# A change to a kernel

A Trainium2 kernel in raw Bass for eight cores. Each change is traced through the code before it is run; then its result is given, and at the end why.

## The inputs

From the reference program:

~~~python
kernel_name = 'mk_xattn_seq_d2_seqx_r8_c8a5bd'
~~~

The reference program's inputs, by name, type and shape, before any split over the cores:

~~~text
x: float32 [16, 56, 128]
ctx_768: float32 [16, 1500, 96]
mask_BxS_bf0: bool [16, 56]
mask_BxS2_bf0: bool [16, 1500]
L0_xattn_ln1_g: float32 [128]
L0_xattn_ln1_b: float32 [128]
L0_xattn_ln2_g: float32 [128]
L0_xattn_ln2_b: float32 [128]
L0_xattn_ln3_g: float32 [128]
L0_xattn_ln3_b: float32 [128]
L0_xattn_sa_wq: float32 [128, 1024]
L0_xattn_sa_wk: float32 [128, 1024]
L0_xattn_sa_wv: float32 [128, 1024]
L0_xattn_sa_wo: float32 [1024, 128]
L0_xattn_sa_bo: float32 [128]
L0_xattn_ca_wq: float32 [128, 1024]
L0_xattn_ca_wk: float32 [96, 1024]
L0_xattn_ca_wv: float32 [96, 1024]
L0_xattn_ca_wo: float32 [1024, 128]
L0_xattn_ca_bo: float32 [128]
L0_xattn_ff_w1: float32 [128, 1024]
L0_xattn_ff_b1: float32 [1024]
L0_xattn_ff_w2: float32 [512, 128]
L0_xattn_ff_b2: float32 [128]
L1_xattn_ln1_w: float32 [128]
L1_xattn_ln1_b: float32 [128]
L1_xattn_qkv_w: float32 [128, 384]
L1_xattn_qkv_b: float32 [384]
L1_xattn_proj_w: float32 [128, 128]
L1_xattn_proj_b: float32 [128]
L1_xattn_ln2_w: float32 [128]
L1_xattn_ln2_b: float32 [128]
L1_xattn_q_w: float32 [128, 128]
L1_xattn_q_b: float32 [128]
L1_xattn_k_w: float32 [96, 128]
L1_xattn_k_b: float32 [128]
L1_xattn_v_w: float32 [96, 128]
L1_xattn_v_b: float32 [128]
L1_xattn_out_w: float32 [128, 128]
L1_xattn_out_b: float32 [128]
L1_xattn_ln3_w: float32 [128]
L1_xattn_ln3_b: float32 [128]
L1_xattn_mlp1_w: float32 [128, 512]
L1_xattn_mlp1_b: float32 [512]
L1_xattn_mlp2_w: float32 [512, 128]
L1_xattn_mlp2_b: float32 [128]
~~~

## The kernel

This version passes the check below. Parts that the changes do not touch are left out, as marked.

~~~python
from contextlib import ExitStack
import numpy as np
import concourse.bass as bass
from concourse import mybir
F32 = mybir.dt.float32
F32R = mybir.dt.float32r
U8 = mybir.dt.uint8
ALU = mybir.AluOpType
ACT = mybir.ActivationFunctionType
AX = mybir.AxisListType
CORES = 8
B, S, T = 2, 56, 1500
D, C, H = 128, 96, 16
DH0, DH1 = 64, 8
PAIRS = H // 2
SLOT = 64
FF = 512
FB = FF // D
HS = PAIRS * S
UNITS = 2 * B
KP = 125
NC = T // KP
BLK = 500
KPAD, WPAD = 128, 112
NB = T // BLK
PB = BLK // KP
# ... lines 27 to 31 left out
ONE, QKB, MASK = 96, 97, 98
CA = MASK + 1
# ... lines 34 to 36 left out
MAX_AT = {12: (1, 1, 1, 1, 2, 1, 1, 2, 1, 1, 0, 0), 9: (1, 1, 1, 1, 1, 1, 1, 1, 1, 0, 0, 0)}
LN_CLOCK, PAIR_CLOCK = 8, 2
AHEAD = 3
LAG = 3
DEPTH = LAG + 1
PAIR_LAG, PAIR_DEPTH = 2, 6
GH_COLS = 32
SPARE = 4
BY_POOL = (1, 3, 5, 7, 9)
NEG_AT, ROW_AT, SHIFT_AT = 9, 10, 11
OUT_AT = 3
HEADS_AT = (NC * B + 4, NC * B + 5)
PICKS_AT, LAST_PICKS_AT = NC * B + 10, NC * (B + 1) + 8
# ... lines 50 to 58 stand in the diff
PICK_BANKS = (5, 0)
TURN_BANKS = (5, 5, 2, 4)
# ... lines 61 to 81 left out
COLW = sum(k for _, k in COLS)
FULL = (("qkv_w", 3 * D), ("proj_w", D), ("out_w", D), ("hmask", H), ("hmask2", PAIRS), ("causal", S),
        ("v_pick", 5 * 2 * (DH1 + 1)), ("q_w", 2 * D), ("kwT", 2 * (QKB + 1)))
FULL_AT = tuple((name, sum(k for _, k in FULL[:i]), k) for i, (name, k) in enumerate(FULL))
FULL_WIDTH = sum(k for _, k in FULL)
ROWS = ["L0_xattn_sa_bo", "L0_xattn_ca_bo", "L0_xattn_ff_b2", "L1_xattn_proj_b", "L1_xattn_out_b",
        "L1_xattn_mlp2_b"]
def program(nc, a, out):
# ... lines 90 to 96 left out
    def sem(name):
        name = run_of(name)[0]
        if name not in sems:
            sems[name] = ctx.enter_context(nc.semaphore(name.replace(".", "_")))
        return sems[name]
    def upto(name, value):
        shared, run = run_of(name)
        stage, _, what = shared.partition(".")
        return sem(name), value + run * FIRST.get(stage, {}).get(what, 1)
    with ctx:
        def sb(name, shape, dt=F32):
            return ctx.enter_context(nc.sbuf_tensor(name, shape, dt))
        ps = ctx.enter_context(nc.psum_tensor("ps", [128, 8, 512], F32))
        ident = sb("ident", [128, 128])
        cols, rows = sb("cols", [128, COLW]), sb("rows", [128, len(ROWS), D])
# ... lines 112 to 116 left out
        var, rstd = sb("var", [128, 1]), sb("rstd", [128, 1])
        norm, hT = sb("norm", [128, D]), sb("hT", [D, 128])
# ... lines 119 to 125 stand in the diff
        v_pick = in_full["v_pick"].rearrange("p (m d) -> p m d", m=SPARE + 1)
# ... lines 127 to 133 stand in the diff
        aT = qT
        k_bd = sb("k_bd", [128, B, PAIRS, 2, S])
        v_bd1 = sb("v_bd1", [128, B, PAIRS, 2, DH1])
        probs = sb("probs", [128, H, SLOT])
        pT_s = sb("pT_s", [128, PAIRS, 128])
        heads = sb("heads", [128, H, DH0])
        heads1 = sb("heads1", [128, H, DH1])
# ... lines 141 to 152 stand in the diff
        q_hi = sb("q_hi", [CA, UNITS, PAIRS, S], F32R)
        q_lo = sb("q_lo", [CA, UNITS, PAIRS, S], F32R)
        pmax, nmax = sb("pmax", [128, B, BATCH_TILES, NB + 1]), sb("nmax", [128, B, BATCH_TILES])
# ... lines 156 to 162 left out
        idle = sb("idle", [128, 128])
        warm = sb("warm", [128, 1])
        with ExitStack() as start:
            def early(name, shape, dt=F32):
                return start.enter_context(nc.sbuf_tensor(name, shape, dt))
# ... lines 168 to 170 left out
            sa_wo, ca_wkT = early("sa_wo", [128, PAIRS, D]), early("ca_wkT", [128, PAIRS, C])
            v_bd = early("v_bd", [128, B, PAIRS, 2, DH0])
# ... lines 173 to 178 stand in the diff
        for name, k in COLS:
            col[name] = cols[:, at:at + k]
            at += k
        def v(i, name, k=0):
            return col[f"L{i}_xattn_{name}"][:, k:k + 1]
        def batch(t, b):
            return t[:, b * SLOT:(b + 1) * SLOT]
        def half(par):
            return slice(par * SLOT, (par + 1) * SLOT)
        def tokens(bank_cols):
            return bank_cols.rearrange("p (n b s) -> p b n s", b=B, s=SLOT)[:, :, :, 0:S]
        def load(sp):
# ... lines 191 to 202 left out
            sp.dma_start(full[:, :], a["full"]).then_inc(sem("layer1_in"), 16)
            sp.dma_start(low_rows[:, :], a["low_rows"]).then_inc(sem("layer1_in"), 16)
# ... lines 205 to 207 left out
            sp.dma_start(vb_bc[:, :], a["vb"].unsqueeze(0).broadcast_to([128, D])).then_inc(sem("layer1_in"), 16)
# ... lines 209 to 211 left out
            sp.dma_start(w2[:, :, :], a["w2"]).then_inc(sem("ff0_in"), 16)
# ... lines 213 to 220 stand in the diff
                pe.matmul(ps[:, bank, 0:128], idle[:, :], idle[:, :], start=True, stop=True)
        def ln_dve(dve, n, g, b_, bank=7, meanwhile=(), src=None):
            tokens_ = x[:, :] if src is None else ps[:, src, 0:D]
            dve.bn_stats(stats[:, :], tokens_).then_inc(sem(n + ".stat"), 1)
            dve.wait_ge(*upto(n + ".stat", 1))
            dve.bn_aggr(mv[:, :], stats[:, :]).then_inc(sem(n + ".mv"), 1)
            dve.wait_ge(*upto(n + ".mv", 1))
# ... lines 228 to 240 stand in the diff
            dve.tensor_scalar(hT[:, :], ps[:, bank, 0:128], g, b_, ALU.mult, ALU.add).then_inc(sem(n + ".hT"), 1)
# ... lines 242 to 245 left out
        def ln_pe(pe, n, bank=7):
            pe.wait_ge(*upto(n + ".norm", 1))
            pe.transpose(ps[:, bank, 0:128], norm[:, :], ident[:, :]).then_inc(sem(n + ".T"), 1)
        def biased_pool(pool, n, row, ln=None):
            if ln is not None:
                pool.wait_ge(*upto("x_copied", ln))
            pool.tensor_tensor(xb[:, :], x[:, :], rows[:, row, :], ALU.add).then_inc(sem(n + ".xb"), 1)
        def residual_pe(pe, n, bank, first):
            pe.wait_ge(*upto(n + ".xb", 1))
            pe.matmul(ps[:, bank, 0:D], ident[:, :], xb[:, :], start=first, stop=False)
# ... lines 256 to 294 left out
        def shifted_dve(dve, n, j, masked):
            dve.wait_ge(*upto(n + ".s", j + 1))
            src = ps[:, 6 + j, 0:HS].rearrange("p (h s) -> p h s", s=S)
# ... lines 298 to 359 left out
        CTX_BANKS = ((6, 7, 0), (1, 3, 4))
# ... lines 361 to 368 left out
        def context_act(act, b, k):
            act.wait_ge(*upto("c_T", NB * b + k + 1))
# ... lines 371 to 377 stand in the diff
            act.copy(cv_hi[b][:, :, :], ctxa[b][0:KP, :, 0:ONE + 1]).then_inc(sem("cv_hi"), 1)
        def rows_lo_pool(pool, b):
            pool.wait_ge(*upto("cv_hi", b + 1))
            pool.tensor_tensor(cv_lo[b][:, :, :], ctxa[b][0:KP, :, 0:ONE + 1], cv_hi[b][:, :, :].bitcast(F32),
                               ALU.subtract).then_inc(sem("cv_lo"), 1)
        def penalty_pool(pool, b):
            pool.wait_ge(*upto("mask_k_in", 16))
            pool.wait_ge(*upto(f"ctx{b}_in", 16))
            pool.tensor_scalar(ctxa[b][0:KP, :, MASK], mask_k[0:KP, b, :], PENALTY, None, ALU.mult).then_inc(sem("pen"), 1)
        def place(u):
            return u % B * 2 + u // B
        def unit(t, u, k):
            return t[0:k, place(u), :, :].rearrange("p h s -> p (h s)")
# ... lines 391 to 404 left out
        def first_maxima_pe(pe, layer, k):
# ... lines 406 to 408 left out
            for i in (2 * k, 2 * k + 1):
                at = i % NB * BLK
                pe.matmul(ps[0:w, FIRST_BANKS[k % 2] + i % 2, 0:BLK], tile(layer, 0, i // NB),
                          c_hi[0][0:(C, CA)[layer], at:at + BLK], start=True, stop=True).then_inc(sem(n + ".piece"), 1)
        def first_maxima_dve(dve, layer):
            n, w = f"ca{layer}", TILE[layer]
            for k in range(MAXIMA // 2):
                bank = FIRST_BANKS[k % 2]
                dve.wait_ge(*upto(n + ".piece", 2 * k + 2))
                at, end = (i + i // NB for i in (2 * k, 2 * k + 1))
# ... lines 419 to 436 left out
        def shift_parts(layer, u):
            w, start = TILE[layer], HS * (u // B) if layer == 0 else 0
            for t in range(start // w, (start + HS - 1) // w + 1):
                low, high = max(t * w, start), min((t + 1) * w, start + HS)
# ... lines 441 to 465 left out
        def scores_first_pe(pe, layer, u, c):
# ... lines 467 to 469 left out
            b, keys = u % B, slice(c * KP, (c + 1) * KP)
# ... lines 471 to 477 stand in the diff
            n, g = f"ca{layer}", NC * u + c
            b, keys = u % B, slice(c * KP, (c + 1) * KP)
            krow, q = ((ONE + 1, q_hi), (CA, q_lo))[layer]
# ... lines 481 to 499 left out
        def values_pe(pe, g):
# ... lines 501 to 510 left out
            high, lows = p_hi[g % DEPTH], p_lo[g % DEPTH]
            dst = ps[0:ONE + 1, 6 + u % 2, 0:HS]
# ... lines 513 to 562 left out
        PICK = 2 * (DH1 + 1)
# ... lines 564 to 574 left out
        def picked_dve(dve, e):
            of = slice(8 * e, 8 * e + 8)
            src = ps[:, PICK_BANKS[e], 0:GH * PICK].rearrange("p (j g d) -> p j g d", j=GH, g=2)
# ... lines 578 to 589 left out
        def headsT_out(copy, eng, j, groups):
            eng.wait_ge(*upto("ca0.oT", j + groups))
            at = 2 * j % 4 * 128
# ... lines 593 to 613 left out
        def headsT1_dve(dve):
            dve.wait_ge(*upto("ca1.oT", 1))
            dve.tensor_copy(aT[:, PAIRS - 1, :], ps[:, 2, 0:128]).then_inc(sem("ca1.aT"), 1)
        def maxima_at(layer, u, c):
            at = MAX_AT[maxima(layer, u)]
            return range(sum(at[:c]), sum(at[:c + 1]))
        def cross_pe(pe, layer):
            n = f"ca{layer}"
            if layer == 0:
                pe.wait_ge(*upto("ca0.qf", UNITS))
            for g in range(NC * UNITS):
                u, c = g // NC, g % NC
# ... lines 626 to 635 stand in the diff
                    pe.wait_ge(*upto(n + ".free", pieces(layer, u + 1)))
# ... lines 637 to 661 left out
                    project_cross0_pe(pe, range(4), 1)
# ... lines 663 to 669 stand in the diff
                value_pair_pe(pe, NC * UNITS - 3)
                value_pair_pe(pe, NC * UNITS - 1)
                keep_clock_pe(pe, 3, 4)
# ... lines 673 to 681 left out
        def first_scores_pe(pe, layer, c):
            n = f"ca{layer}"
            if layer == 0:
# ... lines 685 to 692 stand in the diff
        def cross_act(act, layer):
            scale = (DH0, DH1)[layer] ** -0.5
            for g in range(NC * UNITS):
# ... lines 696 to 701 left out
                if layer == 1 and u == 0 and c - 1 in QUERIES_AT:
                    split_queries1_act(act, B + QUERIES_AT.index(c - 1) // 2, QUERIES_AT.index(c - 1) % 2)
                if layer == 0 and u == B and c == TURNED_AT:
# ... lines 705 to 711 stand in the diff
            for g in range(NC * UNITS):
                u, c = g // NC, g % NC
                if u + 1 < UNITS:
# ... lines 715 to 733 left out
        def cross_pool(pool):
# ... lines 735 to 740 stand in the diff
                mm = pe.matmul(ps[:, 6 + m // 4, (m % 4) * 128:(m % 4 + 1) * 128], ca_wq[:, m * 128:(m + 1) * 128],
# ... lines 742 to 744 left out
        def context_queries0_pe(pe, k):
            if k == 0:
                pe.wait_ge(*upto("ca_wk_in", 16))
            if k in (1, 2):
                pe.wait_ge(*upto("c_lo", NB + k + 1))
# ... lines 750 to 756 left out
        def first_maxima0_pe(pe):
# ... lines 758 to 760 left out
            for k in range(MAXIMA // 2):
# ... lines 762 to 770 left out
                if k >= 4:
                    pe.wait_ge(*upto("ca0.qf", UNITS))
# ... lines 773 to 776 left out
        def query1_pe(pe):
            for e in range(2):
                mm = pe.matmul(ps[:, 7, e * 128:(e + 1) * 128], q_w[:, e, :], hT[:, :], start=True, stop=True)
# ... lines 780 to 785 stand in the diff
                                     ).then_inc(sem("ca1.qk"), 1)
# ... lines 787 to 801 left out
        def low_query1_pool(pool, u):
            pool.wait_ge(*upto("ca1.qk", u + 1))
            pool.wait_ge(*upto("ca1.qm", u + 1))
# ... lines 805 to 808 left out
        def context_queries1_pe(pe, u, lo):
# ... lines 810 to 813 left out
            if u >= B:
# ... lines 815 to 821 stand in the diff
        def split_queries1_act(act, u, lo):
            act.wait_ge(*upto("ca1.c_lo" if lo else "ca1.qc", u + 1))
# ... lines 824 to 905 stand in the diff
            b, k = i // NB, i % NB
            act.wait_ge(*upto("vals.T", i + 1))
            dst = vals[:, b, PB * k:PB * (k + 1), :, :].rearrange("p c g d -> p (c g) d")
            src = ps[0:KP, VALUE_BANKS[i], :].rearrange("p (n d) -> p n d", d=GH_COLS)
            act.copy(dst[:, :, 0:GH_COLS - 1], src[:, :, 0:GH_COLS - 1]).then_inc(sem("vals.most"), 1)
            act.copy(dst[:, :, GH_COLS], src[:, :, GH_COLS - 1]).then_inc(sem("vals.done"), 1)
        def values_rest_pool(pool):
            pool.wait_ge(*upto("ca0.qc", UNITS))
            flat = vals[:, :, :, :, :].rearrange("p b c g d -> p (b c g) d")
            pool.memset(flat[:, :, GH_COLS + 1:2 * GH_COLS], 0.0).then_inc(sem("vals.ones"), 1)
            pool.memset(flat[:, :, GH_COLS - 1], 1.0).then_inc(sem("vals.ones"), 1)
        def query_blocks0(eng, copy, j, par, signal):
            eng.wait_ge(*upto("ca0.q", j + 1))
            src = ps[half(par), 6 + j, :].rearrange("p (m b s) -> p m b s", b=B, s=SLOT)[:, :, :, 0:S]
# ... lines 920 to 922 left out
        def split_queries0_act(act, k):
            act.wait_ge(*upto("ca0.qc", k + 1))
            src = ps[0:C, 2 + k, 0:HS].rearrange("p (h b s) -> p b h s", b=B, s=S)
            act.copy(group(q_hi, k), src).then_inc(sem("ca0.qhi"), 1)
            act.copy(group(q_f, k), src).then_inc(sem("ca0.qf"), 1)
        def split_queries0_pool(pool, k):
            pool.wait_ge(*upto("ca0.qf", k + 1))
            pool.wait_ge(*upto("ca0.qhi", k + 1))
# ... lines 931 to 934 left out
            ins.then_inc(sem("ca0.qlo"), 1)
        def ff_values(m):
            return ps[:, (4, 5, 6, 6)[m], m // 3 * 128:(m // 3 + 1) * 128]
        def ff_pe(pe, layer):
# ... lines 939 to 946 stand in the diff
            for m in range(FB):
                if layer == 0:
                    pe.wait_ge(*upto("ff0.u", m + 1))
# ... lines 950 to 954 left out
            mm.then_inc(sem(n + ".proj"), 1)
# ... lines 956 to 962 left out
        def ff0_dve(dve):
            for m in range(FB):
                dve.wait_ge(*upto("ff0.h", FB + (1, 2, 4, 4)[m]))
                dve.wait_ge(*upto("ff0.g", m + 1))
                dve.scalar_tensor_tensor(gate[:, m, :], ff_values(m), v(0, "ff_b1", m), gate[:, m, :],
# ... lines 968 to 975 stand in the diff
                              pen_s[:, :].unsqueeze(1).broadcast_to([128, 8, S]), start=True, stop=False)
        block = ctx.enter_context(nc.Block())
        scale0, scale1 = DH0 ** -0.5, DH1 ** -0.5
        def qk1_pe(pe):
            pe.wait_ge(*upto("layer1_in", LAYER1))
            pe.matmul(ps[:, 0, 0:128], qkv_w[:, 0:D], hT[:, :], start=True, stop=True).then_inc(sem("sa1.q"), 1)
            pe.matmul(ps[:, 1, 0:128], qkv_w[:, D:2 * D], hT[:, :], start=True, stop=True).then_inc(sem("sa1.k"), 1)
        def q1_act(act):
            act.wait_ge(*upto("sa1.q", 1))
            act.activation(qT[:, 0, :], ps[:, 0, 0:128], ACT.Identity, bias=v(1, "qkv_b", 0)
                           ).then_inc(sem("sa1.q_out"), 1)
        def heads_of(b, j):
            return k_bd[:, b, 4 * j:4 * j + 4, :, :].rearrange("p m r s -> p (m r) s")
        def k1_blocks_dve(dve, j):
            dve.wait_ge(*upto("sa1.k", 1))
            for b in range(B):
                dve.scalar_tensor_tensor(heads_of(b, j),
# ... lines 993 to 995 left out
                                         ALU.add, ALU.mult).then_inc(sem("sa1.kb"), 1)
        def scores1_pe(pe):
            pe.wait_ge(*upto("sa1.q_out", 1))
            for j in range(2):
                pe.wait_ge(*upto("sa1.kb", B * (j + 1)))
                for b in range(B):
                    mm = pe.matmul(ps[half(b), 6 + j, 0:HS], batch(qT[:, 0, :], b),
# ... lines 1003 to 1010 stand in the diff
                    mm = pe.matmul(ps[half(par), 2, b * D:(b + 1) * D], batch(hT, b), qkv_w[:, 2 * D:3 * D],
                                   start=True, stop=True)
            mm.then_inc(sem("sa1.v"), 1)
        def v1_blocks_dve(dve, par):
            dve.wait_ge(*upto("sa1.v", 1))
            dve.wait_ge(*upto("v1_zero", 1))
            bias = vb_bc[half(par), :].rearrange("p (m r d) -> p m r d", r=2, d=DH1)[:, :, par, :]
            src = ps[half(par), 2, 0:B * D].rearrange("p (b m r d) -> p b m r d", b=B, r=2, d=DH1)[:, :, :, par, :]
            dve.tensor_tensor(v_bd1[half(par), :, :, par, :], src,
# ... lines 1020 to 1047 stand in the diff
            pool.tensor_scalar(causal[:, :], causal[:, :], PENALTY, None, ALU.mult).then_inc(sem("pen_s0"), 1)
            pool.wait_ge(*upto("pen_s0", 2))
            pool.tensor_tensor(pen_s[:, :], pen_s[:, :], causal[:, :], ALU.add).then_inc(sem("pen_s"), 1)
        def constants_pool(pool, late):
            if not late:
                pool.memset(idle[:, :], 0.0).then_inc(sem("idle"), 1)
# ... lines 1054 to 1059 left out
            pool.memset(v_bd1[:, :, :, :, :], 0.0).then_inc(sem("v1_zero"), 1)
# ... lines 1061 to 1069 left out
        def _(pool):
# ... lines 1071 to 1086 left out
            values_rest_pool(pool)
            cross_pool(pool)
# ... lines 1089 to 1112 stand in the diff
            ln_pool(pool, "ln5")
            biased_pool(pool, "ff1", 5, 5)
        @block.scalar
        def _(act):
            load_small(act)
            act.wait_ge(*upto("ones", 1))
            act.activation(warm[:, :], ones[:, :], ACT.Exp).then_inc(sem("warm"), 1)
# ... lines 1120 to 1125 stand in the diff
                         ).then_inc(sem("sa0.q_out"), 1)
            act.wait_ge(*upto("k_zero", 1))
            k0_blocks(act, act.copy, 1, 1, "sa0.k_act")
# ... lines 1129 to 1151 left out
            act.wait_ge(*upto("o_ones", 1))
# ... lines 1153 to 1188 stand in the diff
            act.activation(warm[:, :], ones[:, :], ACT.Gelu).then_inc(sem("warm"), 1)
            ff_act(act, 1)
        @block.vector
        def _(dve):
# ... lines 1193 to 1204 left out
            for j in range(2):
                sums_dve(dve, "sa0", j)
            for j in range(2):
                heads0_dve(dve, j)
# ... lines 1209 to 1215 stand in the diff
                query_blocks0(dve, dve.tensor_copy, j, 1, "ca0.q_dve")
# ... lines 1217 to 1221 left out
            dve.wait_ge(*upto("ca0.proj", 1))
            ln_dve(dve, "ln2", v(0, "ln3_g"), v(0, "ln3_b"), 6, src=5)
            ff0_dve(dve)
            dve.wait_ge(*upto("ff0.proj", 1))
# ... lines 1226 to 1229 left out
            shifted_dve(dve, "sa1", 0, True)
# ... lines 1231 to 1241 stand in the diff
            shift_dve(dve, 1, 0)
            cross_dve(dve, 1)
            dve.wait_ge(*upto("ca1.proj", 1))
# ... lines 1245 to 1247 left out
        def _(pe):
# ... lines 1249 to 1269 left out
            pe.wait_ge(*upto("c_lo", 2))
            ln_pe(pe, "ln1")
            pe.wait_ge(*upto("ln1.hT", 1))
# ... lines 1273 to 1312 stand in the diff
            ln_pe(pe, "ln5")
            keep_clock_pe(pe, 6, 1)
            pe.wait_ge(*upto("ln5.hT", 1))
            ff_pe(pe, 1)
def laid_out(inputs):
# ... lines 1318 to 1322 left out
    def of_heads(m, bias):
        m = np.concatenate([m, bias[None]]).reshape(ONE + 1, H, -1)
        return np.concatenate([m, np.tile(np.eye(ONE + 1, dtype=f32)[:, None, ONE:], (1, H, 1))], axis=2)
    def twice(m):
        m = m.reshape(-1, 2, 1, SLOT)
        return np.concatenate([m, m], axis=2).reshape(-1, 2, D)
# ... lines 1329 to 1335 left out
    k_w = np.concatenate([w("L1_xattn_k_w"), np.zeros((1, D), f32), w("L1_xattn_k_b")[None]])
    full = {
        "qkv_w": w("L1_xattn_qkv_w"), "proj_w": w("L1_xattn_proj_w"), "out_w": w("L1_xattn_out_w"),
        "hmask": np.kron(np.eye(H, dtype=f32), np.ones((DH1, 1), f32)),
        "hmask2": np.tile(np.kron(np.eye(PAIRS, dtype=f32), np.ones((DH1, 1), f32)), (2, 1)),
        "causal": np.tile(np.pad(np.triu(np.ones((S, S), f32), 1), ((0, SLOT - S), (0, 0))), (B, 1)),
        "v_pick": pick, "q_w": twice(w("L1_xattn_q_w")),
        "kwT": np.concatenate([k_w.T.reshape(2, SLOT, -1), np.zeros((2, SLOT, QKB + 1), f32)], axis=1
# ... lines 1344 to 1352 stand in the diff
        "cols": np.concatenate([twice(w("L1_xattn_q_b")).reshape(2, D).T if n == "q_b_twice" else w(n).reshape(k, D).T
# ... lines 1354 to 1389 left out
~~~

## The check

Each version is built for the chip and then run in the instruction-level simulator with its race detector on. The run must end, and the outputs must be finite and agree with the reference within bounds. A version can fail by a data race, a semaphore race, a deadlock, NaN or inf, wrong values, a read of memory that it has not written, or a refusal by the build. The simulator fills memory that was never written with NaN and refuses most reads of bytes that still belong to an earlier tile.

## Change 1, to the kernel above

~~~diff
--- before.py
+++ after.py
@@ -50,9 +50,10 @@
 TURN_AT, TURNED_AT = 8, 9
 QUERIES_AT = (4, 6, 8, 10)
 FIRST_BANKS = (0, 6)
-KEY_BANKS = (3, 6, 4, 4, 5, 5, 4, 5, 2, 6, 3, 5)
-KEY_BUFS = 4
-VALUE_BANKS = (7, 3, 1, 4, 3, 5)
+KEY_BANKS = (5, 3, 4, 5, 3, 5)
+BY_DVE = 2
+VALUE_BANKS = (3, 7, 3, 4, 4, 2)
+CONTEXT_AT = ((0,), (1, 2, 3), (4, 5), ())
 GROUPS = 4
 GH = H // GROUPS
 HEADS_BANKS = (5, 7, 0, 1)
@@ -119,7 +120,7 @@
         ca_wo = sb("ca_wo", [128, PAIRS, D])
         ca_wv = sb("ca_wv", [WPAD, H, DH0 + 1])
         w1, w2 = sb("w1", [D, 2 * FF]), sb("w2", [D, FB, D])
-        full, low_rows = sb("full", [128, FULL_WIDTH]), sb("low_rows", [WPAD, 3 * D])
+        full, low_rows = sb("full", [128, FULL_WIDTH]), sb("low_rows", [WPAD, 2 * D])
         in_full = {name: full[:, at:at + k] for name, at, k in FULL_AT}
         qkv_w, proj_w, out_w = in_full["qkv_w"], in_full["proj_w"], in_full["out_w"]
         hmask, hmask2, causal = in_full["hmask"], in_full["hmask2"], in_full["causal"]
@@ -127,7 +128,7 @@
         q_w = in_full["q_w"].rearrange("p (e d) -> p e d", e=2)
         kwT = in_full["kwT"].rearrange("p (e d) -> p e d", e=2)
         v_w = low_rows[0:ONE + 1, 0:D]
-        k_w = low_rows[0:QKB + 1, D:3 * D].rearrange("p (e d) -> p e d", e=2)
+        k_w = low_rows[0:QKB + 1, D:2 * D]
         kwT_r = sb("kwT_r", [D, 2, QKB + 1], F32R)
         m1, m2 = sb("m1", [D, FF]), sb("m2", [D, FB, D])
         qT = sb("qT", [128, PAIRS, 128])
@@ -141,12 +142,12 @@
         hmax, den = sb("hmax", [128, H]), sb("den", [128, H])
         mask_s, mask_k = sb("mask_s", [128, S], U8), sb("mask_k", [KPAD, B, NC], U8)
         pen_s = sb("pen_s", [128, S])
-        k_wr = sb("k_wr", [QKB + 1, 2, 2, D], F32R)
+        k_wr = sb("k_wr", [QKB + 1, 2, D], F32R)
         ctxa = [sb(f"ctxa{b}", [128, NC, CA]) for b in range(B)]
-        k_f = [ctxa[i // 2][:, :, :].rearrange("p n c -> p (n c)")[0:SLOT, i % 2 * BLK:(i % 2 + 1) * BLK]
-               for i in range(KEY_BUFS)]
+        k_f = [ctxa[i // 2][:, :, :].rearrange("p n c -> p (n c)")[:, i % 2 * BLK:(i % 2 + 1) * BLK]
+               for i in range(B * NB - BY_DVE)]
         c_hi = [sb(f"c_hi{b}", [CA, T], F32R) for b in range(B)]
-        c_lo = [sb(f"c_lo{b}", [C, T], F32R) for b in range(B)]
+        c_lo = [sb(f"c_lo{b}", [ONE + 1, T], F32R) for b in range(B)]
         q_bd = sb("q_bd", [128, PAIRS * 2 * B * S])
         q_bd0 = q_bd[:, :].rearrange("p (m r b s) -> p m r b s", m=PAIRS, r=2, b=B)
         q_m = q_bd[:, :].rearrange("p (u h s) -> p u h s", u=UNITS, h=PAIRS)
@@ -173,6 +174,8 @@
             q_f = early("q_f", [C, UNITS, PAIRS, S])
         k_hl = sb("k_hl", [128, UNITS, T], F32R)
         vals = sb("vals", [KP, B, NC, GROUPS, 2 * GH_COLS])
+        with ExitStack() as middle:
+            c_f = [middle.enter_context(nc.sbuf_tensor(f"c_f{b}", [ONE + 1, T], F32)) for b in range(B)]
         qk_hi = sb("qk_hi", [128, UNITS, PAIRS, S], F32R)
         qk_lo = sb("qk_lo", [128, UNITS, PAIRS, S], F32R)
         col, at = {}, 0
@@ -213,8 +216,8 @@
             sp.dma_start(m1[:, :], a["m1"]).then_inc(sem("ff1_in"), 16)
             sp.dma_start(m2[:, :, :], a["m2"]).then_inc(sem("ff1_in"), 16)
         def load_small(act):
+            act.dma_start(cols[:, :], a["cols"]).then_inc(sem("cols_in"), 16)
             act.dma_start(ident[:, :], a["ident"]).then_inc(sem("ident_in"), 16)
-            act.dma_start(cols[:, :], a["cols"]).then_inc(sem("cols_in"), 16)
         LAYER1 = 16 * 5
         def keep_clock_pe(pe, bank, times):
             for _ in range(times):
@@ -228,13 +231,13 @@
             dve.tensor_scalar(var[:, :], mv[:, 1:2], EPS, None, ALU.add).then_inc(sem(n + ".var"), 1)
             if src is not None:
                 dve.tensor_copy(x[:, :], tokens_).then_inc(sem("x_copied"), 1)
-            for b, k in meanwhile[:1]:
-                context_dve(dve, b, k)
+            for work in meanwhile[:1]:
+                work(dve)
             dve.wait_ge(*upto(n + ".rstd", 1))
             dve.tensor_scalar(norm[:, :], tokens_, mv[:, 0:1], rstd[:, :], ALU.subtract, ALU.mult
                               ).then_inc(sem(n + ".norm"), 1)
-            for b, k in meanwhile[1:]:
-                context_dve(dve, b, k)
+            for work in meanwhile[1:]:
+                work(dve)
             if n == "ln0":
                 dve.wait_ge(*upto("cols_in", 16))
             dve.wait_ge(*upto(n + ".T", 1))
@@ -371,7 +374,7 @@
             act.copy(c_hi[b][:, k * BLK:(k + 1) * BLK], ps[0:CA, CTX_BANKS[b][k], 0:BLK]).then_inc(sem("c_hi"), 1)
         def context_dve(dve, b, k):
             dve.wait_ge(*upto("c_hi", NB * b + k + 1))
-            dve.tensor_tensor(c_lo[b][:, k * BLK:(k + 1) * BLK], ps[0:C, CTX_BANKS[b][k], 0:BLK],
+            dve.tensor_tensor(c_lo[b][0:C, k * BLK:(k + 1) * BLK], ps[0:C, CTX_BANKS[b][k], 0:BLK],
                               c_hi[b][0:C, k * BLK:(k + 1) * BLK].bitcast(F32), ALU.subtract).then_inc(sem("c_lo"), 1)
         def rows_hi_act(act, b):
             act.wait_ge(*upto(f"ctx{b}_in", 16))
@@ -471,7 +474,7 @@
             dst = ps[0:KP, 2 + g % 3, 0:HS]
             if layer == 0:
                 pe.matmul(dst, c_hi[b][0:C, keys], unit(q_lo, u, C), start=True, stop=False)
-                pe.matmul(dst, c_lo[b][:, keys], unit(q_hi, u, C), start=False, stop=False)
+                pe.matmul(dst, c_lo[b][0:C, keys], unit(q_hi, u, C), start=False, stop=False)
             else:
                 pe.matmul(dst, k_hl[:, u, keys], unit(qk_hi, u, 128), start=True, stop=False)
         def scores_shifted_pe(pe, layer, u, c):
@@ -626,10 +629,11 @@
                 if c == 0:
                     pe.wait_ge(*upto(n + ".qlo", queries_before(layer, u)))
                     if layer == 1:
-                        pe.wait_ge(*upto("keys.lo", NB * (u + 1)))
                         pe.wait_ge(*upto("ca1.qk", u + 1))
                     if u + 1 < UNITS:
                         pe.wait_ge(*upto(n + ".qhi", queries_before(layer, u + 1)))
+                if layer == 1 and u < B and c % PB == 0:
+                    keys_ready_pe(pe, u * NB + c // PB)
                 if g >= AHEAD:
                     scores_first_pe(pe, layer, u, c)
                 if c == 0:
@@ -663,7 +667,7 @@
             if layer == 0:
                 for g in range(NC * UNITS - LAG, NC * UNITS):
                     values_pe(pe, g)
-                keys_pe(pe, 0)
+                values_chunk_pe(pe, 0, range(PB))
                 for j in (2, 3):
                     heads0_cross_pe(pe, j)
             else:
@@ -685,8 +689,8 @@
                 pe.wait_ge(*upto("ca0.qf", c + 1))
                 pe.wait_ge(*upto("ca0.qlo", queries_before(0, 0)))
             else:
-                pe.wait_ge(*upto(("ca1.qhi", "vals.done", "ca1.qlo")[c], (2, 5, 2)[c]))
-                pe.wait_ge(*upto("keys.lo", NB))
+                pe.wait_ge(*upto(("ca1.qhi", "keys.f", "ca1.qlo")[c], (2, 3, 2)[c]))
+                keys_ready_pe(pe, 0)
             scores_first_pe(pe, layer, 0, c)
         def queries_before(layer, u):
             return 2 * (u // B + 1) if layer == 0 else u + 1
@@ -705,7 +709,7 @@
                     headsT_out(act.copy, act, 0, 2)
             output_act(act, layer, UNITS - 1)
             if layer == 0:
-                keys_act(act, 0)
+                values_act(act, 0)
                 headsT_out(act.copy, act, 2, 1)
                 headsT_out(act.copy, act, 3, 1)
         def cross_dve(dve, layer):
@@ -735,6 +739,9 @@
             for g in range(NC * UNITS):
                 if g % NC in BY_POOL:
                     low(pool, g, ".pl_pool")
+                if g % NC == BY_POOL[-1]:
+                    for i in CONTEXT_AT[g // NC]:
+                        context_f_pool(pool, i)
         def queries0_pe(pe):
             pe.wait_ge(*upto("ca_wq_in", 16))
             for m in range(PAIRS):
@@ -780,6 +787,7 @@
             mm.then_inc(sem("ca1.q"), 1)
         def first_query1_dve(dve):
             dve.wait_ge(*upto("ca1.q", 1))
+            dve.wait_ge(*upto("vals.T", B * NB))
             dve.scalar_tensor_tensor(qk_hi[:, 0, :, :], ps[:, 7, 0:S].unsqueeze(1).broadcast_to([128, PAIRS, S]),
                                      col["q_b_twice"][:, 0:1],
                                      hmask2[:, :].unsqueeze(2).broadcast_to([128, PAIRS, S]), ALU.add, ALU.mult
@@ -815,7 +823,8 @@
                 if lo:
                     pe.wait_ge(*upto("ca1.qhi", u + 1))
                 else:
-                    pe.wait_ge(*upto("ca1.qlo", u) if u > B else upto("vals.done", UNITS + B))
+                    pe.wait_ge(*upto("ca1.qlo", u))
+                    pe.wait_ge(*upto("keys.f", B * NB - BY_DVE))
             pe.matmul(ps[0:QKB + 1, query_bank(u, lo), 0:HS], kwT_r[:, u // B, :],
                       unit((qk_hi, qk_lo)[lo], u, 128), start=True, stop=True
                       ).then_inc(sem("ca1.c_lo" if lo else "ca1.qc"), 1)
@@ -824,82 +833,94 @@
             act.copy(unit((q_hi, q_lo)[lo], u, QKB + 1), ps[0:QKB + 1, query_bank(u, lo), 0:HS]
                      ).then_inc(sem("ca1.qlo" if lo else "ca1.qhi"), 1)
         def first_maxima1_pe(pe):
-            pe.wait_ge(*upto("keys.f", 9))
+            pe.wait_ge(*upto("vals.done", B * NB))
             context_queries1_pe(pe, 0, 0)
-            values_chunk_pe(pe, 3, (2, 3))
+            keep_clock_pe(pe, 0, PAIR_CLOCK)
             pe.wait_ge(*upto("ca1.qhi", 1))
-            pe.wait_ge(*upto("vals.done", 3))
             for k in range(MAXIMA // 2):
                 if k == 1:
                     pe.wait_ge(*upto("ca1.qs", 2))
-                    pe.wait_ge(*upto("keys.f", 10))
                 first_maxima_pe(pe, 1, k)
                 if k == 0:
-                    keys_pe(pe, 11)
-                elif k == 1:
-                    pe.wait_ge(*upto("keys.f", 11))
-                    values_chunk_pe(pe, 4, (0, 1))
+                    pe.wait_ge(*upto("keys.lo", 2 * BY_DVE))
+                    keys_pe(pe, 4)
                 elif k == 2:
-                    pe.wait_ge(*upto("keys.f", 12))
+                    pe.wait_ge(*upto("keys.f", 2))
                     context_queries1_pe(pe, 0, 1)
-                    values_chunk_pe(pe, 4, (2,))
                 elif k == 3:
                     context_queries1_pe(pe, 1, 0)
-                    values_chunk_pe(pe, 4, (3,))
-                    pe.wait_ge(*upto("vals.done", 4))
                     context_queries1_pe(pe, 1, 1)
                 elif k == 4:
                     first_scores_pe(pe, 1, 0)
                     pe.wait_ge(*upto("ca1.qlo", 1))
-                    values_chunk_pe(pe, 5, (0,))
-                else:
-                    values_chunk_pe(pe, 5, (1,))
+                    keys_pe(pe, 5)
+                elif k == 5:
                     for c in range(1, AHEAD):
                         first_scores_pe(pe, 1, c)
-            values_chunk_pe(pe, 5, (2, 3))
             shift_pe(pe, 1, 0)
             keep_clock_pe(pe, 7, PAIR_CLOCK)
         def keys_weights_act(act):
             act.wait_ge(*upto("layer1_in", LAYER1))
-            act.copy(k_wr[:, 0, :, :], k_w[:, :, :]).then_inc(sem("keys.w_hi"), 1)
+            act.copy(k_wr[:, 0, :], k_w[:, :]).then_inc(sem("keys.w_hi"), 1)
             act.copy(kwT_r[:, :, :], kwT[:, :, :]).then_inc(sem("keys.w_hi"), 1)
         def keys_weights_pool(pool):
             pool.wait_ge(*upto("keys.w_hi", 1))
-            pool.tensor_tensor(k_wr[:, 1, :, :], k_w[:, :, :], k_wr[:, 0, :, :].bitcast(F32), ALU.subtract
+            pool.tensor_tensor(k_wr[:, 1, :], k_w[:, :], k_wr[:, 0, :].bitcast(F32), ALU.subtract
                                ).then_inc(sem("keys.w_lo"), 1)
         def key_block(i):
-            u, k = i // NB, i % NB
-            return u, u // B, u % B, slice(k * BLK, (k + 1) * BLK)
+            b, k = i // NB, i % NB
+            return b, slice(k * BLK, (k + 1) * BLK)
+        def key_rows(i, e):
+            b, at = key_block(i)
+            return k_hl[half(e), e * B + b, at], k_hl[half(1 - e), e * B + b, at]
         def keys_pe(pe, i):
-            u, e, b, at = key_block(i)
+            b, at = key_block(i)
             if i == 0:
                 pe.wait_ge(*upto("keys.w_hi", 2))
                 pe.wait_ge(*upto("keys.w_lo", 1))
             dst = ps[:, KEY_BANKS[i], 0:BLK]
-            pe.matmul(dst, k_wr[0:C, 0, e, :], c_lo[b][:, at], start=True, stop=False)
-            pe.matmul(dst, k_wr[:, 1, e, :], c_hi[b][0:QKB + 1, at], start=False, stop=False)
-            pe.matmul(dst, k_wr[:, 0, e, :], c_hi[b][0:QKB + 1, at], start=False, stop=True
+            pe.matmul(dst, k_wr[0:C, 0, :], c_lo[b][0:C, at], start=True, stop=False)
+            pe.matmul(dst, k_wr[:, 1, :], c_hi[b][0:QKB + 1, at], start=False, stop=False)
+            pe.matmul(dst, k_wr[:, 0, :], c_hi[b][0:QKB + 1, at], start=False, stop=True
                       ).then_inc(sem("keys.T"), 1)
         def keys_act(act, i):
-            u, e, b, at = key_block(i)
             act.wait_ge(*upto("keys.T", i + 1))
-            act.copy(k_hl[:, u, at], ps[:, KEY_BANKS[i], 0:BLK]).then_inc(sem("keys.hi"), 1)
-            if i >= KEY_BUFS:
-                act.wait_ge(*upto("keys.lo", i - KEY_BUFS + 1))
-            act.copy(k_f[i % KEY_BUFS], ps[0:SLOT, KEY_BANKS[i], 0:BLK]).then_inc(sem("keys.f"), 1)
+            for e in range(2):
+                act.copy(key_rows(i, e)[0], ps[half(e), KEY_BANKS[i], 0:BLK]).then_inc(sem("keys.hi"), 1)
+            if i >= BY_DVE:
+                act.copy(k_f[i - BY_DVE], ps[:, KEY_BANKS[i], 0:BLK]).then_inc(sem("keys.f"), 1)
+        def keys_dve(dve, i, e):
+            high, low_ = key_rows(i, e)
+            dve.wait_ge(*upto("keys.hi", 2 * i + e + 1))
+            dve.tensor_tensor(low_, ps[half(e), KEY_BANKS[i], 0:BLK], high.bitcast(F32), ALU.subtract
+                              ).then_inc(sem("keys.lo"), 1)
         def keys_pool(pool, i):
-            u, e, b, at = key_block(i)
-            pool.wait_ge(*upto("keys.hi", i + 1))
-            pool.wait_ge(*upto("keys.f", i + 1))
-            pool.tensor_tensor(k_hl[0:SLOT, u, at], k_f[i % KEY_BUFS], k_hl[0:SLOT, u, at].bitcast(F32), ALU.subtract
-                               ).then_inc(sem("keys.lo"), 1)
+            pool.wait_ge(*upto("keys.f", i - BY_DVE + 1))
+            for e in range(2):
+                high, low_ = key_rows(i, e)
+                pool.tensor_tensor(low_, k_f[i - BY_DVE][half(e), :], high.bitcast(F32), ALU.subtract
+                                   ).then_inc(sem("keys.lo_pool"), 1)
+        def keys_ready_pe(pe, i):
+            if i < BY_DVE:
+                pe.wait_ge(*upto("keys.lo", 2 * (i + 1)))
+            else:
+                pe.wait_ge(*upto("keys.lo_pool", 2 * (i - BY_DVE + 1)))
+        def context_f_pool(pool, i):
+            b, k = i // NB, i % NB
+            at = slice(k * BLK, (k + 1) * BLK)
+            pool.wait_ge(*upto("sa0.o", 2))
+            pool.wait_ge(*upto("c_lo", B * NB))
+            pool.wait_ge(*upto("c_lo_row", B))
+            pool.tensor_tensor(c_f[b][:, at], c_hi[b][0:ONE + 1, at].bitcast(F32), c_lo[b][:, at].bitcast(F32), ALU.add
+                               ).then_inc(sem("c_f"), 1)
         def values_chunk_pe(pe, i, chunks):
             b, k = i // NB, i % NB
+            if i == 0 and chunks[0] == 0:
+                pe.wait_ge(*upto("c_f", B * NB))
             for j in chunks:
                 keys = slice((PB * k + j) * KP, (PB * k + j + 1) * KP)
-                dst = ps[0:KP, VALUE_BANKS[i], j * D:(j + 1) * D]
-                pe.matmul(dst, c_hi[b][0:ONE + 1, keys].bitcast(F32), v_w[:, :], start=True, stop=False)
-                mm = pe.matmul(dst, c_lo[b][:, keys].bitcast(F32), v_w[0:C, :], start=False, stop=True)
+                mm = pe.matmul(ps[0:KP, VALUE_BANKS[i], j * D:(j + 1) * D], c_f[b][:, keys], v_w[:, :],
+                               start=True, stop=True)
             if chunks[-1] == PB - 1:
                 mm.then_inc(sem("vals.T"), 1)
         def values_act(act, i):
@@ -939,8 +960,8 @@
             n, wa, wb = f"ff{layer}", (w1, m1)[layer], (w2, m2)[layer]
             pe.wait_ge(*upto(f"ff{layer}_in", 32))
             for m in (list(range(FB, 2 * FB)) + list(range(FB)) if layer == 0 else range(FB)):
-                if layer == 0 and m == 0:
-                    pe.wait_ge(*upto("keys.f", 3))
+                if layer == 0 and m == 2 * FB - 1:
+                    pe.wait_ge(*upto("vals.done", 3))
                 gates = layer == 1 or m >= FB
                 pe.matmul(ps[:, m % FB, 0:128] if gates else ff_values(m), wa[:, m * D:(m + 1) * D], hT[:, :], start=True, stop=True
                           ).then_inc(sem(n + ".h"), 1)
@@ -968,8 +989,8 @@
                                          ALU.add, ALU.mult).then_inc(sem("ff0.u"), 1)
         def penalties_pe(pe):
             pe.wait_ge(*upto("pen_s", 1))
-            pe.wait_ge(*upto("x_copied", 3))
-            pe.wait_ge(*upto("vals.done", 1))
+            pe.wait_ge(*upto("ff0.u", FB))
+            pe.wait_ge(*upto("vals.done", 2))
             for j in range(2):
                 for b in range(B):
                     pe.matmul(ps[half(b), 6 + j, 0:HS], batch(ident, b),
@@ -1003,8 +1024,7 @@
                                    heads_of(b, j).rearrange("p h s -> p (h s)"), start=False, stop=True)
                 mm.then_inc(sem("sa1.s"), 1)
                 if j == 0:
-                    pe.wait_ge(*upto("keys.f", 5))
-                    keys_pe(pe, 5)
+                    keys_pe(pe, 1)
         def v1_pe(pe):
             for b in range(B):
                 for par in range(2):
@@ -1020,28 +1040,27 @@
                               bias.unsqueeze(1).broadcast_to([SLOT, B, PAIRS, DH1]), ALU.add).then_inc(sem("sa1.vb"), 1)
         def values1_pe(pe):
             pe.wait_ge(*upto("sa1.vb", 2))
-            pe.wait_ge(*upto("vals.done", 2))
             pe.wait_ge(*upto("sa1.p", 2))
             for m in range(PAIRS):
                 for b in range(B):
-                    mm = pe.matmul(ps[half(b), 3, m * 2 * DH1:(m + 1) * 2 * DH1], batch(pT_s[:, m, :], b),
+                    mm = pe.matmul(ps[half(b), 0, m * 2 * DH1:(m + 1) * 2 * DH1], batch(pT_s[:, m, :], b),
                                    v_bd1[:, b, m, :, :].rearrange("p r d -> p (r d)"), start=True, stop=True)
             mm.then_inc(sem("sa1.o"), 1)
         def heads1_dve(dve):
             dve.wait_ge(*upto("sa1.o", 1))
             dve.wait_ge(*upto("sa1.inv", 2))
-            dve.tensor_tensor(heads1[:, :, :], ps[:, 3, 0:D].rearrange("p (h d) -> p h d", d=DH1),
+            dve.tensor_tensor(heads1[:, :, :], ps[:, 0, 0:D].rearrange("p (h d) -> p h d", d=DH1),
                               den[:, :].unsqueeze(2).broadcast_to([128, H, DH1]), ALU.mult).then_inc(sem("sa1.on"), 1)
             dve.wait_ge(*upto("sa1.oT", 1))
-            dve.tensor_copy(aT[:, PAIRS - 1, :], ps[:, 4, 0:128]).then_inc(sem("sa1.aT"), 1)
+            dve.tensor_copy(aT[:, PAIRS - 1, :], ps[:, 1, 0:128]).then_inc(sem("sa1.aT"), 1)
         def project1_pe(pe):
             pe.wait_ge(*upto("sa1.on", 1))
-            pe.transpose(ps[:, 4, 0:128], heads1[:, :, :].rearrange("p h d -> p (h d)"), ident[:, :]
+            pe.transpose(ps[:, 1, 0:128], heads1[:, :, :].rearrange("p h d -> p (h d)"), ident[:, :]
                          ).then_inc(sem("sa1.oT"), 1)
-            keep_clock_pe(pe, 3, 2)
-            residual_pe(pe, "sa1", 5, True)
+            keep_clock_pe(pe, 7, 2)
+            residual_pe(pe, "sa1", 6, True)
             pe.wait_ge(*upto("sa1.aT", 1))
-            pe.matmul(ps[:, 5, 0:D], aT[:, PAIRS - 1, :], proj_w[:, :], start=False, stop=True).then_inc(sem("sa1.proj"), 1)
+            pe.matmul(ps[:, 6, 0:D], aT[:, PAIRS - 1, :], proj_w[:, :], start=False, stop=True).then_inc(sem("sa1.proj"), 1)
         def penalties_pool(pool):
             pool.wait_ge(*upto("layer1_in", LAYER1))
             pool.tensor_scalar(pen_s[:, :], mask_s[:, :], PENALTY, None, ALU.mult).then_inc(sem("pen_s0"), 1)
@@ -1089,24 +1108,17 @@
             penalties_pool(pool)
             ln_pool(pool, "ln2")
             biased_pool(pool, "ff0", 2, 2)
-            for i in range(3):
-                keys_pool(pool, i)
             ln_pool(pool, "ln3")
             biased_pool(pool, "sa1", 3, 3)
-            for i in (3, 4):
-                keys_pool(pool, i)
-            for i in range(5, 8):
-                keys_pool(pool, i)
             ln_pool(pool, "ln4")
             biased_pool(pool, "ca1", 4, 4)
             masked_query1_pool(pool, 0)
             low_query1_pool(pool, 0)
             masked_query1_pool(pool, 1)
-            keys_pool(pool, 8)
             low_query1_pool(pool, 1)
             for u in range(B, UNITS):
                 masked_query1_pool(pool, u)
-            for i in range(9, UNITS * NB):
+            for i in range(BY_DVE, B * NB):
                 keys_pool(pool, i)
             for u in range(B, UNITS):
                 low_query1_pool(pool, u)
@@ -1120,6 +1132,9 @@
             for t in (q_hi, q_lo):
                 act.copy(t[ONE:CA, :, :, :].rearrange("p u h s -> p (u h s)"),
                          ones[ONE:CA, :].broadcast_to([CA - ONE, UNITS * HS])).then_inc(sem("q_ones"), 1)
+            act.wait_ge(*upto("idle", 1))
+            for b in range(B):
+                act.copy(c_lo[b][C:ONE + 1, :], idle[C:ONE + 1, 0:1].broadcast_to([1, T])).then_inc(sem("c_lo_row"), 1)
             for j in range(2):
                 act.wait_ge(*upto("sa0.q", j + 1))
                 act.copy(qT[:, 4 * j:4 * j + 4, :].rearrange("p m k -> p (m k)"), ps[:, j, :]
@@ -1153,36 +1168,33 @@
             cross_act(act, 0)
             act.wait_ge(*upto("warm", 1))
             act.activation(warm[:, :], ones[:, :], ACT.Gelu).then_inc(sem("warm"), 1)
-            for i in (1, 2):
-                keys_act(act, i)
+            values_act(act, 1)
+            values_act(act, 2)
             ff_act(act, 0)
-            values_act(act, 0)
             act.wait_ge(*upto("warm", 2))
             act.activation(warm[:, :], ones[:, :], ACT.Exp).then_inc(sem("warm"), 1)
-            for i in (3, 4):
-                keys_act(act, i)
+            values_act(act, 3)
             q1_act(act)
-            values_act(act, 1)
-            keys_act(act, 5)
+            keys_act(act, 0)
+            keys_act(act, 1)
             exp_act(act, "sa1", 0, scale1)
             exp_act(act, "sa1", 1, scale1)
             for j in range(2):
                 probsT_act(act, "sa1", j)
-            for i in range(6, 11):
-                keys_act(act, i)
-            values_act(act, 2)
+            values_act(act, 4)
+            values_act(act, 5)
+            keys_act(act, 2)
+            keys_act(act, 3)
+            split_queries1_act(act, 0, 0)
             query1_act(act)
-            split_queries1_act(act, 0, 0)
-            values_act(act, 3)
-            keys_act(act, 11)
+            keys_act(act, 4)
             high_query1_act(act, 1)
             split_queries1_act(act, 0, 1)
             for lo in range(2):
                 split_queries1_act(act, 1, lo)
-            values_act(act, 4)
+            keys_act(act, 5)
             for u in range(B, UNITS):
                 high_query1_act(act, u)
-            values_act(act, 5)
             first_shift_act(act, 1)
             cross_act(act, 1)
             act.wait_ge(*upto("warm", 3))
@@ -1209,7 +1221,8 @@
             for k in range(NB):
                 context_dve(dve, 0, k)
             dve.wait_ge(*upto("sa0.proj", 1))
-            ln_dve(dve, "ln1", v(0, "ln2_g"), v(0, "ln2_b"), meanwhile=((1, 0), (1, 1)), src=2)
+            ln_dve(dve, "ln1", v(0, "ln2_g"), v(0, "ln2_b"), src=2,
+                   meanwhile=(lambda dve: context_dve(dve, 1, 0), lambda dve: context_dve(dve, 1, 1)))
             dve.wait_ge(*upto("q_zero", 1))
             context_dve(dve, 1, 2)
             for j in range(2):
@@ -1231,11 +1244,15 @@
             shifted_dve(dve, "sa1", 1, True)
             for par in range(2):
                 v1_blocks_dve(dve, par)
+            for e in range(2):
+                keys_dve(dve, 0, e)
             for j in range(2):
                 sums_dve(dve, "sa1", j)
             heads1_dve(dve)
+            for e in range(2):
+                keys_dve(dve, 1, e)
             dve.wait_ge(*upto("sa1.proj", 1))
-            ln_dve(dve, "ln4", v(1, "ln2_w"), v(1, "ln2_b"), src=5)
+            ln_dve(dve, "ln4", v(1, "ln2_w"), v(1, "ln2_b"), src=6)
             first_query1_dve(dve)
             first_maxima_dve(dve, 1)
             negated_dve(dve, 1, 0)
@@ -1273,40 +1290,38 @@
             queries0_pe(pe)
             first_maxima0_pe(pe)
             cross_pe(pe, 0)
-            for i in (1, 2):
-                keys_pe(pe, i)
-            values_chunk_pe(pe, 0, (0, 1))
-            pe.wait_ge(*upto("keys.f", 2))
+            values_chunk_pe(pe, 1, range(PB))
+            pe.wait_ge(*upto("vals.done", 1))
+            values_chunk_pe(pe, 2, range(PB))
             ln_pe(pe, "ln2", 6)
-            values_chunk_pe(pe, 0, (2, 3))
+            keep_clock_pe(pe, 1, 2)
             pe.wait_ge(*upto("ln2.hT", 1))
             ff_pe(pe, 0)
-            for i in (3, 4):
-                keys_pe(pe, i)
-            values_chunk_pe(pe, 1, (0, 1))
+            penalties_pe(pe)
+            values_chunk_pe(pe, 3, (0, 1))
             ln_pe(pe, "ln3", 1)
-            values_chunk_pe(pe, 1, (2, 3))
+            values_chunk_pe(pe, 3, (2, 3))
             pe.wait_ge(*upto("ln3.hT", 1))
             qk1_pe(pe)
-            penalties_pe(pe)
+            keys_pe(pe, 0)
             scores1_pe(pe)
             v1_pe(pe)
-            keys_pe(pe, 6)
+            pe.wait_ge(*upto("vals.done", 4))
+            values_chunk_pe(pe, 4, range(PB))
+            keep_clock_pe(pe, 0, 2)
             probsT_pe(pe, "sa1")
-            pe.wait_ge(*upto("keys.f", 6))
-            keys_pe(pe, 7)
+            values_chunk_pe(pe, 5, range(PB))
             values1_pe(pe)
-            keys_pe(pe, 8)
-            pe.wait_ge(*upto("keys.f", 8))
             project1_pe(pe)
-            for i in (9, 10):
-                keys_pe(pe, i)
-            values_chunk_pe(pe, 2, (0, 1))
+            pe.wait_ge(*upto("vals.done", 5))
+            keys_pe(pe, 2)
+            pe.wait_ge(*upto("keys.lo", 2))
+            keys_pe(pe, 3)
+            keep_clock_pe(pe, 7, 1)
             ln_pe(pe, "ln4")
-            values_chunk_pe(pe, 2, (2, 3))
+            keep_clock_pe(pe, 0, 1)
             pe.wait_ge(*upto("ln4.hT", 1))
             query1_pe(pe)
-            values_chunk_pe(pe, 3, (0, 1))
             first_maxima1_pe(pe)
             cross_pe(pe, 1)
             keep_clock_pe(pe, 6, LN_CLOCK)
@@ -1344,9 +1359,9 @@
                               ).transpose(1, 0, 2),
     }
     v_w = np.concatenate([w("L1_xattn_v_w"), w("L1_xattn_v_b")[None]])
-    low_rows = np.zeros((WPAD, 3 * D), f32)
+    low_rows = np.zeros((WPAD, 2 * D), f32)
     low_rows[0:ONE + 1, 0:D] = v_w
-    low_rows[0:QKB + 1, D:3 * D] = twice(k_w).reshape(QKB + 1, 2 * D)
+    low_rows[0:QKB + 1, D:2 * D] = k_w
     ca_wv = of_heads(w("L0_xattn_ca_wv"), np.zeros(H * DH0, f32))
     shared = {
         "ident": np.eye(128, dtype=f32),
~~~

### Trace

1. The hunks, in order.
 - Constants: KEY_BANKS shrinks to six entries, BY_DVE is 2, VALUE_BANKS becomes (3,7,3,4,4,2), and CONTEXT_AT is new.
 - low_rows, k_w and k_wr lose one copy of the key weights. k_f becomes 128 partitions by four buffers. c_lo gains row 96.
 - c_f takes space that qk_hi and qk_lo reuse.
 - load_small swaps two DMAs. ln_dve takes callables. The matmuls that read c_lo slice 0:C.
 - cross_pe, first_scores_pe, cross_act and cross_pool get new waits and value work.
 - first_query1_dve waits on vals.T.
 - context_queries1 and first_maxima1 are reordered.
 - The key functions are split among ACT, DVE and Pool.
 - values_chunk_pe uses c_f. The ff0 and penalties waits change.
 - scores1, values1 (bank 0), project1 (banks 1 and 6), the engine programs and the host layout change.

2. Key layout. `key_rows(i, e)` gives high at half(e) and low at half(1-e) of `k_hl[:, e * B + b, at]`. For i=0 the units are 0 and 2; for i=5 they are 1 and 3, columns 1000:1500. Is the swapped order for e=1 harmful? q_w and hmask2 are doubled by `twice` and `np.tile`, so both halves of qk_hi hold the same query and the sum is symmetric. k_w is 98x128 on the host and on the chip. The inputs of the subtraction share a half, and only the output starts in the other.

3. Buffers k_f. i-BY_DVE runs 0..3, ctxa[0] or ctxa[1], columns 0:500 or 500:1000 of 12*99 = 1188. Each buffer is written once, so the dropped reuse wait is not needed. keys_pool waits keys.f i-1, and `keys.hi` copies precede that on ACT's FIFO queue.

4. c_f. CONTEXT_AT lists 0..5 once, so `c_f` reaches 6 and the PE wait of B*NB is met. Row 96 of c_lo is written by ACT from idle after `idle`, and context_f_pool waits `c_lo_row` 2 and `c_lo` 6. Row 96 of c_f is then the ones row. Can qk_hi be written over c_f too early? `dve.wait_ge(*upto("vals.T", B * NB))` holds the first write until the last read; high_query1_act follows values_act(5) on ACT, and low_query1_pool waits ca1.qk. The early tensors below c_f are partly left out; `sa0.o` and the cross chain precede its first write.

5. Layer 0's tail. Values 0 take bank 3 after `values_pe` of g=46, the last score there. Values 1 take bank 7, values 2 bank 3 after vals.done 1. Gates m=4..7 go to banks 0..3; m=7 waits vals.done 3, and ACT runs values_act(1) and (2) before ff_act(0). This closes without a cycle.

6. Penalties now run before ln3 on banks 6 and 7. ff_values bank 6 is covered by `ff0.u`, and values 1 in bank 7 by vals.done 2. Does the ff0 projection lie in 6 or 7? That line is left out. The old order put values 0 in bank 7 with ACT reading it after ff_act(0), and no printed PE wait on vals.done came before the projection, which speaks against bank 7. This is not settled further here.

7. Later key banks. Key 2 (bank 4) waits vals.done 5, so values 4 are out. Key 3 (bank 5) waits keys.lo 2, so both DVE reads of key 0 are done. Key 4 (bank 3) waits keys.lo 4. Key 5 (bank 5) waits ca1.qlo 1, which ACT signals after keys_act(3). Scores c=1 in bank 3 wait keys.f 3, which is keys_act(4). In cross_pe, keys_ready_pe is called at c = 0, 4, 8 of units 0 and 1; units 2 and 3 share those blocks.

8. Bank 2 in layer 1's self-attention. v1_pe writes `ps[half(par), 2, b * D:(b + 1) * D]` and signals sa1.v. v1_blocks_dve reads `ps[half(par), 2, 0:B * D]` and signals `sa1.vb`, twice. VALUE_BANKS[5] is 2. PE's new order is v1_pe, the wait for vals.done 4, values_chunk 4 (bank 4), keep_clock (bank 0), probsT_pe, then `values_chunk_pe(pe, 5, range(PB))`, and only then values1_pe with `pe.wait_ge(*upto("sa1.vb", 2))`. values_chunk_pe waits only when i == 0.

9. Does anything earlier imply sa1.vb 2? vals.done 4 counts values_act(0..3), which ACT issues before q1_act, so it says nothing about v1. probsT_pe transposes probabilities, made by exp_act from shifted_dve 0 and 1. On DVE those come before v1_blocks_dve; the sums, keys_dve and heads1 come after it. An exponential that follows shift 1 shows no completion of v1_blocks. probsT_pe's body is left out; a wait on the sums or on sa1.vb there would close the question. Yet values1_pe keeps its own sa1.vb wait right after, and den is applied only in heads1_dve, so the transposes need no sums.

10. The old code had bank 2 next in `KEY_BANKS[8]`, with keys_pe(8) issued after values1_pe, hence after sa1.vb 2. The move removes that ordering. Values 5 write partitions 0..124 of bank 2, columns 0..511, over the 0..255 that DVE reads in both halves. The Trainium skill's PSUM page says a TensorE write against a VectorE read in one bank and quadrant collides, and asks for a semaphore guard by bank and quadrant.

11. Remaining banks. values1 takes bank 0 after sa1.p 2; project1 uses bank 1 after sa1.on, bank 6 after the shifted reads that feed exp, and ln4 uses bank 7. values_act(5) is passed before first_maxima1 through vals.done 6. ACT's order (keys 0 and 1, exp, probsT, values 4 and 5, keys 2 and 3) matches PE's issue, so no cycle appears.

12. Weighing: the value matmul of block 5 into bank 2 has no printed order against v1_blocks_dve's read, while the other moved accesses carry a wait. The unseen bodies of probsT_pe and the ff0 projection leave some doubt. The expected first failure is an unordered PSUM access in bank 2.

Verdict before the run: it fails with a data race (chance of passing: 36 in 100).

### Result

The version failed with a data race.

~~~text
PsumBankConflict: PSUM bank conflict (core 0): PE WRITE(ps) and the earlier DVE READ(ps) both use PSUM bank 2, partitions 0-31, and nothing orders them: the earlier instruction is DVE instruction #140 and engine PE is only synchronized with DVE instructions through #139.
Prior Instruction I-1113 : DVE TensorTensor wait:S[v1_zero]>=1 out=[dt.float32@v_bd1_set:[[256, 64], [16, 16], [1, 8]]] in=[dt.float32@ps_set+1024:[[4096, 64], [16, 16], [1, 8]], dt.float32@vb_bc_set:[[128, 64], [0, 2], [16, 8], [1, 8]]] op=AluOpType.add  update:S[sa_vb]++1
Current Instruction I-2118 :  PE Matmult out=[dt.float32@ps_set+1024:[[4096, 125], [1, 128]]] in=[dt.float32@low_rows_set:[[256, 97], [1, 128]], dt.float32@c_f1_set+1000:[[1500, 97], [1, 125]]] start_tensor_calc=True stop_tensor_calc=True tile_size=(128, 128) tile_position=(0, 0) 
~~~

## Trying a fix

Steps 8 to 10 found this fault. The PE Matmult I-2118, chunk 0 of values 5, writes bank 2; I-1113, DVE #140, is `v1_blocks_dve` with par 0, which signals `sa_vb`. PE is ordered only through #139. `sa1.vb` at 2 covers both halves.

~~~diff
--- before.py
+++ after.py
@@ -1311,4 +1311,5 @@
             keep_clock_pe(pe, 0, 2)
             probsT_pe(pe, "sa1")
+            pe.wait_ge(*upto("sa1.vb", 2))
             values_chunk_pe(pe, 5, range(PB))
             values1_pe(pe)
~~~

The wait puts both DVE reads of bank 2 before all four matmuls of values 5. It closes no cycle: `v1_pe` is issued earlier, and `v1_zero` and the DVE shifts need nothing from values 5. The count is the one `values1_pe` already uses. The remaining risk is a fault hidden behind this one, in the reordered layer 1 maxima, whose query banks are left out; the printed later bank reuses carry waits. Chance of passing: 80 in 100.

The patched version failed with a data race.

~~~text
RaceCondition: Serialization hazard (Pool instruction with Q7 core 4 writing SBUF partitions 64-79 then Pool instruction with Q7 core 0 writing SBUF partitions 64-79): the earlier instruction is Pool instruction #74 and engine Pool is only synchronized with Pool instructions through #71 when the current instruction issues; two Q7 cores both reading, or both writing, the same 16 SBUF partitions at the same time can corrupt data and hang the Pool engine (seen on trn2 hardware). Make the Pool engine wait for the earlier instruction's completion before it issues the current one.
Earlier instruction:
I-228 :  PL TensorTensor wait:S[ca_qs]>=2 out=[dt.float32@q_bd_set+1344:[[1792, 128], [1, 448]]] in=[dt.float32@qT_set+320:[[1024, 128], [0, 8], [1, 56]], dt.float32@full_set+656:[[1262, 128], [1, 8], [0, 56]]] op=AluOpType.mult  update:S[ca_qm]++1
Current instruction:
[cut]
~~~

### A second try, on top of the first

The bank 2 fault is gone; a second one that it hid now shows. Pool #74, I-228, writes `q_bd` from offset 1344, which is 3 * 448: the mask of u = 3, on 128 partitions, so core 4 writes 64-79. The current instruction is cut. Next in program order is `keys_pool(pool, 2)`, whose e = 0 output is `half(1)`. Cores count from partition 64 there, so core 0 writes 64-79. The change's `half(1 - e)` rows set this off; the old low part started at 0. The last wait on a Pool result reaches only #71. Waiting for `ca1.qm` at 4 covers #74. The same slip likely follows the loop, where `low_query1_pool` likely writes all 128 partitions, so the eight `keys.lo_pool` counts must be awaited. Within the loop rows map to the same core for both e.

~~~diff
--- before.py
+++ after.py
@@ -1119,6 +1119,8 @@
             for u in range(B, UNITS):
                 masked_query1_pool(pool, u)
+            pool.wait_ge(*upto("ca1.qm", UNITS))
             for i in range(BY_DVE, B * NB):
                 keys_pool(pool, i)
+            pool.wait_ge(*upto("keys.lo_pool", 2 * (B * NB - BY_DVE)))
             for u in range(B, UNITS):
                 low_query1_pool(pool, u)
~~~

Both waits count instructions Pool has already issued: four masks, then two subtractions for each of four key blocks, 8 in all. Neither can close a cycle. Between e = 0 and e = 1 core 0 reads and writes partitions 0-15 and 64-79 in both, so no core meets another's rows. What stays open is a later fault in the layer 1 cross attention, whose bank tables and bodies are partly left out. Chance of passing: 80 in 100.

The patched version passed the check.

The run confirms that the three waits together pass; no run tested the wait before or after the `keys_pool` loop alone, and the patched version was not run on a chip. They cure both faults, giving up only the overlap of values 5 with the v1 reads and of Pool cores at the two borders of the loop. That `low_query1_pool` writes all 128 partitions was a guess at a left-out body, so the need for the third wait is not shown. The current instruction of the second message is cut; that it belongs to `keys_pool(pool, 2)` is inferred from the program order and from core 0 writing 64-79.

## Why change 1 failed

The rule on the Trainium skill's PSUM page decides the first fault: a PE write and a DVE access to one bank and quadrant need an order. Before the change, the next use of bank 2, `keys_pe(pe, 8)`, followed `values1_pe` and its `sa1.vb` wait.

The second fault needs another rule. Q7 cores are counted from the operand's start partition, and by the skill's GPSIMD page consecutive Pool instructions are no barrier between cores. Two cores must not both write, or both read, the same 16 partitions at the same time, and one must not read rows that another is still writing; a wait on the earlier completion keeps them apart. The old `keys_pool` read and wrote `0:SLOT`, so each core kept its own rows without a wait.

A chip could be harmed (not run): the matmul could overwrite unread v values, and overlapping accesses raise PSUM_COLLISION and can return wrong read data. The message on Pool names corruption and a hang.

The trace in hindsight. The verdict was right. Steps 8 to 10 decided it: bank 2, the late `sa1.vb` wait and the lost order of `keys_pe(pe, 8)`.

Step 2 saw that only the output starts in the other half, but asked just about values; it missed which Q7 core then writes those rows, the second fault.

Step 11 is false in "matches PE's issue": PE issues value block 4 before `probsT_pe`, while ACT runs `probsT_act` before `values_act(act, 4)`. No cycle follows from that.

Step 9 rested on the left-out `probsT_pe`; the message settles that nothing there waits on `sa1.vb`. Step 6 rested on the left-out ff0 projection bank; the patched version keeps the moved penalties and passes, so the simulator finds no fault there. Step 4 leaned on partly unseen early tensors, which also pass.

To carry over. When a change of bank table and issue order puts a PE write into a bank that another engine reads, check that PE is already ordered, by its own wait or through another engine, after that reader's completion; a wait standing later on PE's queue does not guard the write. When a Pool operand gets a new start partition, recount which core touches which rows against the instructions before and after it.
